# Conditioned low-rank mixing, grouped convolution and gated-LoRA FFN over batch pairs

A Trainium2 kernel in Tile, and a series of changes to it. Each change is traced through the code, then its result is given.

The kernel treats 128 batches as 64 pairs. For each pair PE mixes channels and DVE adds a low-rank update to `x`, the result goes through a DRAM tile into one of three `X` buffers for the grouped convolution, and two pairs at a time then pass a feed-forward product that needs seven half products in place of eight, plus a gated LoRA term. `condition` and `agg_all` compute per-batch weights; the first six pairs build their own (`attx`, `mv`, `bdx`) so that work can start before the DRAM copy is ready. Loads run on the SP, Activation and Pool queues, those of `x` into rotating pools (`xpool` with 8 slots, `xtp` with 3), while four PSUM banks of tag `bank` serve short results and four single-slot tags `pb0` to `pb3` hold the open products. `manual_schedule` over all five engines keeps the written order, and waits between engines follow from which tile each instruction reads or writes.

## The inputs

The reference program's inputs, by name, type and shape:

~~~text
x: float32 [128, 64, 1024]
cond_128: float32 [128, 128]
fside_S_0: float32 [64]
L0_cond_W0: float32 [128, 128]
L0_cond_b0: float32 [128]
L0_cond_W1: float32 [128, 128]
L0_cond_b1: float32 [128]
L0_cond_W2: float32 [128, 8]
L0_cond_b2: float32 [8]
L0_cond_weight: float32 [8, 64, 64, 1]
L0_cond_bias_k: float32 [8, 64]
L0_ffn_A: float32 [1024, 128]
L0_ffn_B: float32 [1024, 128]
L0_ffn_bias: float32 [1024]
L1_cond_weight: float32 [64, 16, 9]
L1_cond_c_weight: float32 [64, 128]
L1_ffn_W_up: float32 [1024, 1024]
L1_ffn_gate_w: float32 [4, 1024]
L1_ffn_expert_bias: float32 [4]
L1_ffn_lora_A: float32 [4, 8, 1024]
L1_ffn_lora_B: float32 [4, 1024, 8]
~~~

## The kernel

This version passes the check below.

~~~python
from contextlib import ExitStack
import numpy as np
import concourse.bass as bass
import concourse.tile as tile
from concourse import mybir
from concourse.masks import make_identity
from concourse._compat import with_exitstack
F32 = mybir.dt.float32
AF = mybir.ActivationFunctionType
ALU = mybir.AluOpType
AX = mybir.AxisListType
PSUM = bass.MemoryType.PSUM
P = 128
NB, CH, L = 128, 64, 1024
NPAIR = NB // 2
GP = 2
NG = NPAIR // GP
NC = L // P
Q = 8
GC = 16
NGC = CH // GC
BG = 2 * NGC
PAD = 4
E, R = 4, 8
ER = E * R
GL = E + ER
HC = NC // 2
N = 512
GT = 64
NX = 3
NBD = 3
FIRST = 6
PK = tuple(np.cumsum([0, P, P, 1, 1, P, 8, 8, CH, CH, E]).tolist())
@with_exitstack
def block(ctx: ExitStack, tc: tile.TileContext, a: dict, out: bass.AP):
    nc = tc.nc
    const = ctx.enter_context(tc.tile_pool(name="const", bufs=1))
    xpool = ctx.enter_context(tc.tile_pool(name="xpool", bufs=8))
    xtp = ctx.enter_context(tc.tile_pool(name="xtp", bufs=3))
    ps = ctx.enter_context(tc.tile_pool(name="ps", bufs=4, space=PSUM))
    psb = ctx.enter_context(tc.tile_pool(name="psb", bufs=1, space=PSUM))
    xbp = ctx.enter_context(tc.tile_pool(name="xbp", bufs=2))
    x1d = ctx.enter_context(tc.tile_pool(name="x1d", bufs=NX, space=bass.MemoryType.DRAM))
    bcp = ctx.enter_context(tc.tile_pool(name="bcp", bufs=3))
    z0p = ctx.enter_context(tc.tile_pool(name="z0p", bufs=2))
    cvp = ctx.enter_context(tc.tile_pool(name="cvp", bufs=1))
    ytp = ctx.enter_context(tc.tile_pool(name="ytp", bufs=2))
    sp = ctx.enter_context(tc.tile_pool(name="sp", bufs=2))
    sums = ctx.enter_context(tc.tile_pool(name="sums", bufs=1))
    tmp = ctx.enter_context(tc.tile_pool(name="tmp", bufs=1))
    dram = ctx.enter_context(tc.tile_pool(name="dram", bufs=1, space=bass.MemoryType.DRAM))
    ET = mybir.EngineType
    ctx.enter_context(tc.manual_schedule(engines={ET.PE, ET.Pool, ET.SP, ET.Activation, ET.DVE}))
    def bank(name):
        return ps.tile([P, 512], F32, tag="bank", name=name)
    def loaded(name, shape, src=None, tag=None, eng=nc.sync):
        t = const.tile(shape, F32, tag=tag or name, name=name)
        eng.dma_start(t, a[name] if src is None else src)
        return t
    ident = const.tile([P, P], F32, name="ident")
    make_identity(nc, ident)
    xs, xts, bds, bcs = {}, {}, {}, {}
    def load_x(pr, eng=nc.gpsimd):
        xts[pr] = xtp.tile([P, NC, P], F32, tag="xt", name=f"xt{pr}")
        xs[pr] = xpool.tile([P, L], F32, tag="x", name=f"x{pr}")
        eng.dma_start(xts[pr], a["xt"][pr])
        eng.dma_start(xs[pr], a["x"][pr])
    BD = []
    for i in range(NBD):
        t = const.tile([P, GP, 2, CH], F32, name=f"bd{i}")
        nc.vector.memset(t, 0.0)
        BD.append(t)
    pk = const.tile([P, PK[-1]], F32, name="pk")
    nc.sync.dma_start(pk[:, : PK[4]], a["pk"][:, : PK[4]])
    nc.sync.dma_start(pk[:, PK[4] :], a["pk"][:, PK[4] :])
    condT, w0, b0, b1, w1, w2, b2, cwT, fs, ebias = (pk[:, f:t] for f, t in zip(PK, PK[1:]))
    warm = const.tile([P, 1], F32, name="warm")
    nc.vector.memset(warm, 0.0)
    nc.scalar.activation(warm, warm, AF.Gelu)
    bk = loaded("bias_k", [8, CH])
    bt = loaded("B", [P, NC, P])
    load_x(0, nc.sync)
    at = loaded("AT", [P, L])
    wk = loaded("wk", [P, 8, 2, CH], eng=nc.scalar)
    fbias = loaded("ffn_bias", [P, L], a["ffn_bias"].unsqueeze(0).partition_broadcast(P), eng=nc.scalar)
    W = {}
    def load_w(name, eng):
        pool = tmp if name == "12" else const
        W[name] = pool.tile([P, HC, N], F32, tag="tmp" if name == "12" else f"w{name}", name=f"w{name}")
        eng.dma_start(W[name], a[f"w{name}"])
    def w_sums():
        for name, x, y, op in (
            ("T1", "12", "11", ALU.subtract),
            ("T2", "22", "T1", ALU.subtract),
            ("T3", "22", "12", ALU.subtract),
            ("-T4", "21", "T2", ALU.subtract),
        ):
            W[name] = const.tile([P, HC, N], F32, name=f"w{name}")
            nc.vector.tensor_tensor(W[name], W[x], W[y], op)
    X = []
    for i in range(NX):
        t = cvp.tile([P, BG, P + 1], F32, tag=f"X{i}", name=f"X{i}")
        nc.gpsimd.memset(t[0 : P // 2, :, 0:1], 0.0)
        nc.gpsimd.memset(t[P // 2 : P, :, P : P + 1], 0.0)
        X.append(t)
    att = const.tile([P, 4, 32], F32, name="att")
    nc.gpsimd.memset(att, 0.0)
    ones = const.tile([P, P], F32, name="ones")
    nc.gpsimd.memset(ones, 1.0)
    rank = const.tile([P, E], F32, name="rank")
    for e in range(E):
        nc.gpsimd.memset(rank[:, e : e + 1], float(E - e))
    sel = const.tile([P, FIRST, CH, 2], F32, name="sel")
    nc.vector.tensor_copy(
        sel,
        ident[:, : 2 * FIRST].rearrange("p (t b) -> p t b", b=2).unsqueeze(2).to_broadcast([P, FIRST, CH, 2]),
    )
    fold = const.tile([P, GL], F32, name="fold")
    nc.vector.tensor_tensor(fold, ident[:, :GL], ident[:, GT : GT + GL], ALU.add)
    aggd = dram.tile([NB, CH, CH], F32, name="aggd")
    smalld = dram.tile([NB, 2, CH], F32, name="smalld")
    def load_cond(g):
        if g * GP >= FIRST:
            bds[g] = BD[g % NBD]
            for b in range(2):
                nc.sync.dma_start(
                    bds[g].rearrange("(r two) t b o -> two r t b o", two=2)[b, :, :, b, :],
                    aggd.rearrange("(t two) r o -> two r t o", two=2)[b, :, g * GP : (g + 1) * GP],
                )
        bcs[g] = bcp.tile([P, GP, 2, 2, CH], F32, tag="bc", name=f"bc{g}")
        nc.sync.dma_start(
            bcs[g].rearrange("p t b k o -> p (t b k o)"),
            smalld[2 * g * GP : 2 * (g + 1) * GP]
            .rearrange("b k o -> (b k o)")
            .unsqueeze(0)
            .partition_broadcast(P),
        )
    def mlp(w, h, b, name):
        p = bank(f"p{name}")
        nc.tensor.matmul(p[:, :NB], w, h, start=True, stop=True)
        o = const.tile([P, NB], F32, tag=name, name=name)
        nc.scalar.activation(o, p[:, :NB], AF.Gelu, bias=b)
        return o
    def condition():
        h = mlp(w1, mlp(w0, condT, b0, "h0"), b1, "h1")
        p = bank("plogit")
        nc.tensor.matmul(p[:, :8], h, w2, start=True, stop=True)
        lg = const.tile([P, 8], F32, name="lg0")
        nc.vector.tensor_tensor(lg, p[:, :8], b2, ALU.add)
        nmx = const.tile([P, 1], F32, name="nmx")
        nc.vector.tensor_reduce(nmx, lg, AX.X, ALU.max, negate=True)
        ex = const.tile([P, 8], F32, name="ex")
        nc.scalar.activation(ex, lg, AF.Exp, bias=nmx)
        sm = const.tile([P, 1], F32, name="sm")
        nc.vector.tensor_reduce(sm, ex, AX.X, ALU.add)
        rs = const.tile([P, 1], F32, name="rs")
        nc.vector.reciprocal(rs, sm)
        nc.vector.tensor_scalar(att[:, :, :8], ex.unsqueeze(1).to_broadcast([P, 4, 8]), rs, None, ALU.mult)
    def turn_att():
        p = bank("pattT")
        nc.tensor.transpose(p[:, :P], att.rearrange("p j k -> p (j k)"), ident)
        nc.scalar.copy(attT, p[:, :P])
    bred = const.tile([P, P], F32, name="bred")
    def b_sums():
        p = bank("pbsum")
        nc.tensor.matmul(p[:8, :P], ones[:, :8], bred, start=True, stop=True)
        nc.tensor.matmul(p[:, P : P + 1], bred, ones[:, :1], start=True, stop=True)
        nc.scalar.copy(bs8, p[:8, :P])
        nc.scalar.copy(bsum, p[:, P : P + 1])
    attx, bdx, mv = {}, {}, {}
    def own_att(pr):
        p = bank(f"pattx{pr}")
        nc.tensor.matmul(p[:, :8], sel[:, pr].rearrange("p o b -> p (o b)"), att[:, 0, :8], start=True, stop=True)
        attx[pr] = const.tile([P, 8], F32, name=f"attx{pr}")
        nc.vector.tensor_copy(attx[pr], p[:, :8])
    def own_bias(pr):
        mv[pr] = const.tile([8, 2, CH], F32, name=f"mv{pr}")
        for b in range(2):
            nc.scalar.activation(mv[pr][:, b], bk, AF.Copy, scale=attT[:8, 2 * pr + b : 2 * pr + b + 1])
    def own_bd(pr):
        bdx[pr] = const.tile([P, 2, CH], F32, name=f"bdx{pr}")
        for k in range(8):
            w = attx[pr][:, k : k + 1]
            if k == 0:
                nc.vector.tensor_scalar(bdx[pr], wk[:, k], w, None, ALU.mult)
            else:
                nc.vector.scalar_tensor_tensor(bdx[pr], wk[:, k], w, bdx[pr], ALU.mult, ALU.add)
    def own(pr):
        own_att(pr)
        own_bias(pr)
        own_bd(pr)
    bs8 = const.tile([8, P], F32, name="bs8")
    attT = const.tile([P, NB], F32, name="attT")
    bsum = const.tile([P, 1], F32, name="bsum")
    def condition_rest():
        p = bank("psmall")
        nc.tensor.matmul(p[:, :CH], attT[:8, :], bk, start=True, stop=True)
        nc.tensor.matmul(p[:, CH : 2 * CH], condT, cwT, start=True, stop=True)
        small = const.tile([NB, 2, CH], F32, name="small")
        nc.scalar.copy(small[:, 0], p[:, :CH])
        nc.vector.tensor_tensor(small[:, 1], p[:, CH : 2 * CH], fs, ALU.add)
        return small
    def agg_all():
        for h in range(2):
            agg = tmp.tile([NB, 4, 512], F32, tag="tmp", name=f"agg{h}")
            ps4 = [bank(f"pagg{h}_{j}") for j in range(4)]
            for j in range(4):
                rows = slice(32 * j, 32 * (j + 1))
                nc.tensor.matmul(ps4[j], attT[rows, :], wa[rows, h], start=True, stop=True)
            for j in range(4):
                if j % 2:
                    nc.scalar.copy(agg[:, j], ps4[j])
                else:
                    nc.vector.tensor_copy(agg[:, j], ps4[j])
            nc.sync.dma_start(
                aggd.rearrange("b i o -> b (i o)").rearrange("b (j h n) -> h b j n", j=4, h=2)[h], agg
            )
    xbs, z0s, yts, opened = {}, {}, {}, {}
    def layer0_in(pr):
        xt = xts.pop(pr)
        pxb = bank(f"pxb{pr}")
        for c in range(NC):
            nc.tensor.matmul(pxb[:, :P], xt[:, c, :], bt[:, c, :], start=(c == 0), stop=(c == NC - 1))
        xb = xbp.tile([P, P], F32, tag="xb", name=f"xb{pr}")
        nc.scalar.copy(xb, pxb[:, :P])
        xbs[pr] = xb
    def layer0_mix(pr):
        g, t = pr // GP, pr % GP
        own = pr < FIRST
        pz = bank(f"pz{pr}")
        bd = bdx[pr] if own else bds[g][:, t]
        nc.tensor.matmul(pz[:, :P], xbs.pop(pr), bd.rearrange("p b o -> p (b o)"), start=True, stop=not own)
        z0 = z0p.tile([P, P], F32, tag="z0", name=f"z0_{pr}")
        to = z0.rearrange("k (o b) -> k b o", b=2)
        pzv = pz[:, :P].rearrange("k (b o) -> k b o", b=2)
        if own:
            nc.tensor.matmul(pz[:, :P], bs8, mv[pr].rearrange("k b o -> k (b o)"), start=False, stop=True)
            nc.scalar.copy(to, pzv)
        else:
            nc.vector.scalar_tensor_tensor(to, bcs[g][:, t, :, 0, :], bsum, pzv, ALU.mult, ALU.add)
        z0s[pr] = z0
    def layer0_out(pr, cond=None):
        x, z0 = xs[pr], z0s.pop(pr)
        xt = X[pr % NX]
        d = x1d.tile([Q, P, P], F32, tag="x1d", name=f"x1d{pr}")
        dv = d.rearrange("q (c g) m -> (q c) g m", g=BG)
        h = P // 2
        for hf in range(2):
            cols = slice(hf * 512, (hf + 1) * 512)
            qs = slice(hf * Q // 2, (hf + 1) * Q // 2)
            pd = bank(f"pd{pr}_{hf}")
            nc.tensor.matmul(pd, z0, at[:, cols], start=True, stop=True)
            nc.vector.tensor_tensor(x[:, cols], pd, x[:, cols], ALU.add)
            nc.sync.dma_start(
                d[qs].rearrange("q r m -> r q m"), x[:, cols].rearrange("r (q m) -> r q m", m=P)
            )
        if cond is not None:
            nc.sync.dma_start(smalld, cond)
        nc.sync.dma_start(xt[h:, :, :P], dv[:h])
        nc.sync.dma_start(xt[:h, :, 1 : P + 1], dv[h:])
    def conv(pr, batches=(0, 1)):
        xt = X[pr % NX]
        if pr % 2 == 0 and 0 in batches:
            yts[pr // 2] = ytp.tile([P, Q, 2, P], F32, tag="yt", name=f"yt{pr // 2}")
        yt = yts[pr // 2][:, :, pr % 2]
        for b in batches:
            pc = bank(f"pc{pr}_{b}")
            for g in range(NGC):
                for s in range(2):
                    nc.tensor.matmul(
                        pc[:, g * P : (g + 1) * P],
                        xt[:, 2 * g + b, s : s + P],
                        ws[:, g, s, :],
                        start=(s == 0),
                        stop=(s == 1),
                    )
            nc.vector.tensor_tensor(
                yt.rearrange("m q (o g two) -> m two g q o", two=2, g=NGC)[:, b],
                pc.rearrange("m (g q o) -> m g q o", g=NGC, q=Q),
                bcs[pr // GP][:, pr % GP, b, 1, :]
                .rearrange("m (g o) -> m g o", g=NGC)
                .unsqueeze(2)
                .to_broadcast([P, NGC, Q, GC]),
                ALU.add,
            )
    def product(to, yt, w, first=True):
        for c in range(HC):
            nc.tensor.matmul(
                to, yt[:, c], w[:, c], start=first and c == 0, stop=c == HC - 1, skip_group_check=not first
            )
    def halves(d):
        yt = yts[d]
        return [[yt[:, h * HC : (h + 1) * HC, t] for h in range(2)] for t in range(2)]
    def ffn_a(d):
        opened[d] = [psb.tile([P, N], F32, tag=f"pb{i}", name=f"pb{i}_{d}") for i in range(4)]
        product(opened[d][0], halves(d)[0][0], W["11"])
        v = sums.tile([P, N], F32, tag="v", name=f"v{d}")
        nc.scalar.copy(v, opened[d][0])
        return v
    def ffn_sums(d):
        (a0, a1), (b0, b1) = halves(d)
        s = [sums.tile([P, HC, P], F32, tag=f"s{i}", name=f"s{i}_{d}") for i in range(4)]
        nc.gpsimd.tensor_tensor(s[0], b0, b1, ALU.add)
        nc.gpsimd.tensor_tensor(s[1], s[0], a0, ALU.subtract)
        nc.gpsimd.tensor_tensor(s[2], a0, b0, ALU.subtract)
        nc.gpsimd.tensor_tensor(s[3], a1, s[1], ALU.subtract)
        return s
    def gate_in(d):
        yt = yts[d]
        pg = bank(f"pg{d}")
        for c in range(NC):
            rows = slice(c % 2 * GT, (c % 2 + 1) * GT)
            nc.tensor.matmul(
                pg[rows, : 2 * P],
                gl[:, c, :],
                yt[:, c].rearrange("p t r -> p (t r)"),
                start=c < 2,
                stop=c >= NC - 2,
            )
        zg = sp.tile([P, 2, P], F32, tag="zg", name=f"zg{d}")
        nc.scalar.copy(zg.rearrange("p t r -> p (t r)"), pg[:, : 2 * P])
        return zg
    def gate(d, zg):
        pt = bank(f"pgt{d}")
        for t in range(2):
            nc.tensor.matmul(pt[:, t * GL : (t + 1) * GL], zg[:, t], fold, start=True, stop=True)
        pv = pt[:, : 2 * GL].rearrange("p (t c) -> p t c", t=2)
        lg = sp.tile([P, 2, E], F32, tag="lg", name=f"lg{d}")
        nc.vector.tensor_tensor(lg, pv[:, :, :E], ebias.unsqueeze(1).to_broadcast([P, 2, E]), ALU.add)
        mx = sp.tile([P, 2], F32, tag="mx", name=f"mx{d}")
        nc.vector.tensor_reduce(mx, lg, AX.X, ALU.max)
        sc = sp.tile([P, 2, E], F32, tag="sc", name=f"sc{d}")
        nc.vector.tensor_tensor(sc, lg, mx.unsqueeze(2).to_broadcast([P, 2, E]), ALU.is_equal)
        nc.vector.tensor_tensor(sc, sc, rank.unsqueeze(1).to_broadcast([P, 2, E]), ALU.mult)
        ms = sp.tile([P, 2], F32, tag="ms", name=f"ms{d}")
        nc.vector.tensor_reduce(ms, sc, AX.X, ALU.max)
        oh = sp.tile([P, 2, E], F32, tag="oh", name=f"oh{d}")
        nc.vector.tensor_tensor(oh, sc, ms.unsqueeze(2).to_broadcast([P, 2, E]), ALU.is_equal)
        zm = sp.tile([P, 2, 2, E, R], F32, tag="zm", name=f"zm{d}")
        for h in range(2):
            nc.vector.tensor_tensor(
                zm[:, :, h],
                pv[:, :, E:].rearrange("p t (e r) -> p t e r", e=E),
                oh.unsqueeze(3).to_broadcast([P, 2, E, R]),
                ALU.mult,
            )
        return zm
    def turn(d, zm):
        p = bank(f"pzt{d}")
        nc.tensor.transpose(p[:, :P], zm.rearrange("p t h e r -> p (t h e r)"), ident)
        zt = sp.tile([P, P], F32, tag="zt", name=f"zt{d}")
        nc.scalar.copy(zt, p[:, :P])
        return zt
    def ffn(d, v, s):
        (a0, a1), (b0, b1) = halves(d)
        p = opened.pop(d)
        xa, xb = xs.pop(2 * d), xs.pop(2 * d + 1)
        lo, hi = slice(0, N), slice(N, L)
        zg = gate_in(d)
        if d:
            product(p[0], a1, W["21"], False)
        product(p[1], s[1], W["T2"])
        u2 = sums.tile([P, N], F32, tag="u2", name=f"u2_{d}")
        nc.vector.tensor_tensor(u2, p[1], v, ALU.add)
        zm = gate(d, zg)
        product(p[2], s[2], W["T3"])
        u3 = sums.tile([P, N], F32, tag="u3", name=f"u3_{d}")
        nc.vector.tensor_tensor(u3, p[2], u2, ALU.add)
        nc.gpsimd.tensor_tensor(xa[:, hi], xa[:, hi], u2, ALU.add)
        nc.gpsimd.tensor_tensor(xb[:, lo], xb[:, lo], u2, ALU.add)
        nc.gpsimd.tensor_tensor(xb[:, hi], xb[:, hi], u3, ALU.add)
        zt = turn(d, zm)
        product(p[3], s[0], W["T1"])
        nc.vector.tensor_tensor(xb[:, hi], p[3], xb[:, hi], ALU.add)
        product(p[2], b1, W["-T4"], False)
        product(p[3], s[3], W["22"], False)
        del yts[d]
        last = bank(f"pl{d}")
        for j, to in enumerate((p[0], p[3], p[2], last)):
            rows = slice(j * ER, (j + 1) * ER)
            nc.tensor.matmul(to, zt[rows, :], lb[rows, :], start=j == 3, stop=True, skip_group_check=j < 3)
        for x, cols, part in ((xa, lo, p[0]), (xa, hi, p[3]), (xb, lo, p[2]), (xb, hi, last)):
            nc.vector.tensor_tensor(x[:, cols], part, x[:, cols], ALU.add)
            if part is p[3]:
                nc.sync.dma_start(out[2 * d], xa)
        nc.sync.dma_start(out[2 * d + 1], xb)
    def add_fbias(pr, eng):
        eng.tensor_tensor(xs[pr], xs[pr], fbias, ALU.add)
    def layer0(pr, conved=None):
        if pr < NPAIR:
            layer0_in(pr)
        if conved is not None:
            conv(conved, (0,))
        if pr < NPAIR:
            layer0_mix(pr)
        if conved is not None:
            conv(conved, (1,))
        if pr < NPAIR:
            layer0_out(pr)
    condition()
    nc.vector.tensor_reduce(bred, bt.rearrange("p c k -> p k c"), AX.X, ALU.add)
    ws = loaded("ws", [P, NGC, 2, P], eng=nc.scalar)
    own_att(0)
    turn_att()
    own_bias(0)
    layer0_in(0)
    b_sums()
    own_bd(0)
    add_fbias(0, nc.vector)
    layer0_mix(0)
    load_w("11", nc.scalar)
    small = condition_rest()
    layer0_out(0, small)
    load_cond(0)
    load_x(1, nc.sync)
    load_w("21", nc.sync)
    load_x(2, nc.sync)
    gl = loaded("gl", [P, NC, GT])
    lb = loaded("lb", [P, N])
    own(1)
    own(2)
    add_fbias(1, nc.gpsimd)
    load_w("12", nc.gpsimd)
    load_w("22", nc.gpsimd)
    add_fbias(2, nc.gpsimd)
    load_x(3)
    add_fbias(3, nc.gpsimd)
    conv(0)
    own(3)
    v = ffn_a(0)
    layer0(1)
    load_cond(1)
    product(opened[0][0], halves(0)[0][1], W["21"], False)
    layer0(2)
    layer0(3)
    conv(1)
    w_sums()
    load_x(4)
    load_x(5)
    wa = loaded("wa", [P, 2, 512], tag="wk", eng=nc.gpsimd)
    for d in range(NPAIR // 2):
        pairs = [pr for pr in (2 * d + 4, 2 * d + 5) if pr < NPAIR]
        if d:
            v = ffn_a(d)
        else:
            own(4)
            own(5)
        s = ffn_sums(d)
        if pairs:
            load_cond(d + 2)
        for pr in pairs:
            add_fbias(pr, nc.gpsimd)
        ffn(d, v, s)
        if d == 0:
            agg_all()
        for t in range(2):
            if 2 * d + 6 + t < NPAIR:
                load_x(2 * d + 6 + t)
            if 2 * d + 2 < NPAIR:
                layer0(2 * d + 4 + t, 2 * d + 2 + t)
def _by_rows(v):
    v = v.reshape(2, NGC, GC, *v.shape[2:])
    return np.moveaxis(v, (2, 1, 0), (0, 1, 2)).reshape(P, *v.shape[3:])
def _by_channel(w, axis):
    return np.take(w, np.arange(CH).reshape(NGC, GC).T.ravel(), axis)
def _phased(w):
    return w.reshape(*w.shape[:-1], P, Q).swapaxes(-1, -2).reshape(w.shape)
def _rows(w):
    n = w.shape[0]
    return _phased(w).T.reshape(Q, P, n).transpose(1, 0, 2)
def _taps(w):
    ws = np.zeros((Q, GC, NGC, 2, Q, GC), w.dtype)
    for g in range(NGC):
        own = w[g * GC : (g + 1) * GC]
        for s in range(2):
            for p in range(Q):
                for q in range(Q):
                    k = Q * s + p - q
                    if 0 <= k < w.shape[2]:
                        ws[p, :, g, s, q, :] = own[:, :, k].T
    return ws.reshape(P, NGC, 2, P)
def kernel(**inputs):
    import concourse.bacc as bacc
    from concourse.bass_utils import run_bass_kernel_spmd
    i = {k: np.asarray(v) for k, v in inputs.items()}
    x = _phased(np.stack([_by_rows(i["x"][2 * t : 2 * t + 2]) for t in range(NPAIR)]))
    w = _by_channel(_by_channel(i["L0_cond_weight"][..., 0], 1), 2).transpose(2, 0, 1)[..., None]
    wup = _phased(_rows(i["L1_ffn_W_up"]))
    lora_b = _phased(i["L1_ffn_lora_B"].transpose(0, 2, 1).reshape(ER, L))
    lora_a = i["L1_ffn_lora_A"].reshape(ER, L)
    arrays = {
        "x": x,
        "xt": x.reshape(NPAIR, P, NC, P).transpose(0, 3, 2, 1),
        "pk": np.concatenate(
            [
                i["cond_128"].T,
                i["L0_cond_W0"],
                i["L0_cond_b0"][:, None],
                i["L0_cond_b1"][:, None],
                i["L0_cond_W1"],
                i["L0_cond_W2"],
                np.tile(i["L0_cond_b2"], (P, 1)),
                i["L1_cond_c_weight"].T,
                np.tile(i["fside_S_0"], (P, 1)),
                np.tile(i["L1_ffn_expert_bias"], (P, 1)),
            ],
            1,
        ),
        "wk": np.stack(
            [np.pad(w, ((0, 0),) * 3 + ((b, 1 - b),)) for b in range(2)], 1
        ).reshape(P, 8, CH, 2).swapaxes(2, 3),
        "wa": np.pad(
            w[..., 0].swapaxes(0, 1).reshape(8, 4, 1024).swapaxes(0, 1), ((0, 0), (0, 24), (0, 0))
        ).reshape(P, 2, 512),
        "bias_k": _by_channel(i["L0_cond_bias_k"], 1),
        "AT": _phased(i["L0_ffn_A"].T),
        "B": _rows(i["L0_ffn_B"].T),
        "ffn_bias": _phased(i["L0_ffn_bias"]),
        "ws": _taps(i["L1_cond_weight"]),
        "gl": np.pad(_rows(np.concatenate([i["L1_ffn_gate_w"], lora_a])), ((0, 0), (0, 0), (0, GT - GL))),
        **{
            f"w{h + 1}{k + 1}": wup[:, h * HC : (h + 1) * HC, k * N : (k + 1) * N]
            for h in range(2)
            for k in range(2)
        },
        "lb": np.concatenate([lora_b[:, :N], lora_b[:, N:]] * 2),
    }
    arrays = {k: np.ascontiguousarray(v) for k, v in arrays.items()}
    nc = bacc.Bacc("TRN2", target_bir_lowering=False, num_devices=1)
    aps = {
        k: nc.dram_tensor(f"in_{k}", v.shape, mybir.dt.from_np(v.dtype), kind="ExternalInput").ap()
        for k, v in arrays.items()
    }
    out = nc.dram_tensor("out", (NPAIR, P, L), F32, kind="ExternalOutput").ap()
    with tile.TileContext(nc) as tc:
        block(tc, aps, out)
    r = run_bass_kernel_spmd(nc, [{f"in_{k}": v for k, v in arrays.items()}], core_ids=[0])
    got = r.results[0]["out"].reshape(NPAIR, GC, NGC, 2, Q, P)
    return np.ascontiguousarray(got.transpose(0, 3, 2, 1, 5, 4)).reshape(NB, CH, L)
~~~

## The check

Each version is built for the chip and then run in the instruction-level simulator with its race detector on. The run must end, and the outputs must be finite and agree with the reference within bounds. A version can fail by a data race (a PSUM bank conflict among them), a semaphore race, a deadlock, NaN or inf, wrong values, a read of memory that it has not written, or a refusal by the build. The simulator fills memory that was never written with NaN and refuses most reads of bytes that still belong to an earlier tile. Tile gives a tile its slot at its first write; tiles of one tag take their slots in the order in which the code first writes them, while other ready work may be reordered; a deadlock over slots is found when the kernel is built.

## Change 1, to the kernel above

~~~diff
--- before.py
+++ after.py
@@ -449,6 +449,8 @@
         if pairs:
             load_cond(d + 2)
         for pr in pairs:
+            if pr + 2 < NPAIR:
+                load_x(pr + 2)
             add_fbias(pr, nc.gpsimd)
         ffn(d, v, s)
         if d == 0:
~~~

The loop now calls `load_x(pr + 2)` before `add_fbias(pr, nc.gpsimd)`, while the later `load_x(2 * d + 6 + t)` stays, so most pairs are loaded twice. Two things are to be checked: whether the early `xt` tiles can get `xtp` slots while the current pairs' tiles await `layer0_in`, and whether `add_fbias` and `layer0_out` use the same, last loaded `xs[pr]`.

`xtp` has 3 slots. In trip `d = 0` pairs 4 and 5 hold two until `layer0_in(4)` and `layer0_in(5)`; `layer0_in(3)`, before the loop, frees the third, and the early tile of pair 6 takes it. The later `load_x(2 * d + 6 + t)` rebinds `xts[6]` before its pop, so the early tile's only access is its own DMA, and the slot returns when that DMA ends. Pair 7's early tile takes this slot and gives it back the same way. In later trips `layer0_in` of pair 2d + 3, one trip back, frees the third slot, so no early load waits for `ffn(d, v, s)`.

Both guards admit pairs 6 to 63, so every early `xs[pr]` is rebound. Trip `d` calls `add_fbias` on pairs 2d + 4 and 2d + 5, last bound after the previous trip's `ffn`, or before the loop for 4 and 5. `layer0_out` in trip `d` looks up the same key and finds the bias added once. Six live tiles and two early ones fill the 8 slots of `xpool`.

Verdict: it passes the check.

Result: the version passed the check.

## Change 2, to the kernel above

~~~diff
--- before.py
+++ after.py
@@ -185,10 +185,6 @@
                 nc.vector.tensor_scalar(bdx[pr], wk[:, k], w, None, ALU.mult)
             else:
                 nc.vector.scalar_tensor_tensor(bdx[pr], wk[:, k], w, bdx[pr], ALU.mult, ALU.add)
-    def own(pr):
-        own_att(pr)
-        own_bias(pr)
-        own_bd(pr)
     bs8 = const.tile([8, P], F32, name="bs8")
     attT = const.tile([P, NB], F32, name="attT")
     bsum = const.tile([P, 1], F32, name="bsum")
@@ -416,24 +412,24 @@
     load_w("21", nc.sync)
     load_x(2, nc.sync)
     gl = loaded("gl", [P, NC, GT])
+    load_w("22", nc.sync)
+    load_w("12", nc.sync)
     lb = loaded("lb", [P, N])
-    own(1)
-    own(2)
+    for pr in range(1, FIRST):
+        own_att(pr)
+        own_bias(pr)
+        own_bd(pr)
     add_fbias(1, nc.gpsimd)
-    load_w("12", nc.gpsimd)
-    load_w("22", nc.gpsimd)
     add_fbias(2, nc.gpsimd)
     load_x(3)
     add_fbias(3, nc.gpsimd)
     conv(0)
-    own(3)
     v = ffn_a(0)
     layer0(1)
     load_cond(1)
-    product(opened[0][0], halves(0)[0][1], W["21"], False)
     layer0(2)
+    conv(1)
     layer0(3)
-    conv(1)
     w_sums()
     load_x(4)
     load_x(5)
@@ -442,9 +438,6 @@
         pairs = [pr for pr in (2 * d + 4, 2 * d + 5) if pr < NPAIR]
         if d:
             v = ffn_a(d)
-        else:
-            own(4)
-            own(5)
         s = ffn_sums(d)
         if pairs:
             load_cond(d + 2)
~~~

The change runs the `own_*` steps for pairs 1 to 5 in one early loop, loads `w22` and `w12` on `nc.sync`, moves `conv(1)` before `layer0(3)`, and removes the early `W["21"]` product. Two things are to be checked: whether `conv(1)` finds `X[1]` and `bcs[0]` complete at its new place, and whether `opened[0][0]` receives the `W["21"]` product before it is read out.

`conv(1)` reads `X[1]` and `bcs[0]`, since 1 // 2 = 0. The two DMAs that end `layer0_out(1)` fill `X[1]`, and `layer0(1)` stands above the new place; `layer0(2)` fills `X[2]`, and the next writer of `X[1]` is `layer0_out(4)`, inside the loop. `bcs[0]` is written by `load_cond(0)`, after `nc.sync.dma_start(smalld, cond)`. The reads are ordered after these writes, so this place holds.

`ffn_a(0)` opens `opened[0][0]` with 4 matmuls: chunks 0 to 3 of `yts[0]` against `W["11"]`. Chunks 4 to 7 belong to `W["21"]`. The line that issued them for pair 0 is deleted, and `ffn` still guards its own with `if d:`, which is false at `d = 0`. The only other matmul into `p[0]` is the LoRA one with `j` equal to 0. DVE then adds `p[0]` into `xa[:, lo]`, and `out[0]` is stored. Half of the 1024-term sum is missing from 512 of the columns of batches 0 and 1, so these outputs are wrong.

Verdict: it gives wrong values.

Result: the version gave wrong values.

~~~text
output 0 (128, 64, 1024): relative error 6.180e-02 (under 2e-2 is asked for); farthest at (1, 39, 96): 14.313060760498047 for 102.51226806640625
~~~

## Change 3, to the kernel above

~~~diff
--- before.py
+++ after.py
@@ -185,10 +185,6 @@
                 nc.vector.tensor_scalar(bdx[pr], wk[:, k], w, None, ALU.mult)
             else:
                 nc.vector.scalar_tensor_tensor(bdx[pr], wk[:, k], w, bdx[pr], ALU.mult, ALU.add)
-    def own(pr):
-        own_att(pr)
-        own_bias(pr)
-        own_bd(pr)
     bs8 = const.tile([8, P], F32, name="bs8")
     attT = const.tile([P, NB], F32, name="attT")
     bsum = const.tile([P, 1], F32, name="bsum")
@@ -357,8 +353,7 @@
         xa, xb = xs.pop(2 * d), xs.pop(2 * d + 1)
         lo, hi = slice(0, N), slice(N, L)
         zg = gate_in(d)
-        if d:
-            product(p[0], a1, W["21"], False)
+        product(p[0], a1, W["21"], False)
         product(p[1], s[1], W["T2"])
         u2 = sums.tile([P, N], F32, tag="u2", name=f"u2_{d}")
         nc.vector.tensor_tensor(u2, p[1], v, ALU.add)
@@ -416,24 +411,24 @@
     load_w("21", nc.sync)
     load_x(2, nc.sync)
     gl = loaded("gl", [P, NC, GT])
+    load_w("22", nc.sync)
+    load_w("12", nc.sync)
     lb = loaded("lb", [P, N])
-    own(1)
-    own(2)
+    for pr in range(1, FIRST):
+        own_att(pr)
+        own_bias(pr)
+        own_bd(pr)
     add_fbias(1, nc.gpsimd)
-    load_w("12", nc.gpsimd)
-    load_w("22", nc.gpsimd)
     add_fbias(2, nc.gpsimd)
     load_x(3)
     add_fbias(3, nc.gpsimd)
     conv(0)
-    own(3)
     v = ffn_a(0)
     layer0(1)
     load_cond(1)
-    product(opened[0][0], halves(0)[0][1], W["21"], False)
     layer0(2)
+    conv(1)
     layer0(3)
-    conv(1)
     w_sums()
     load_x(4)
     load_x(5)
@@ -442,9 +437,6 @@
         pairs = [pr for pr in (2 * d + 4, 2 * d + 5) if pr < NPAIR]
         if d:
             v = ffn_a(d)
-        else:
-            own(4)
-            own(5)
         s = ffn_sums(d)
         if pairs:
             load_cond(d + 2)
~~~

The change groups the `own_*` steps, loads `w22` and `w12` on `nc.sync`, moves `conv(1)` before `layer0(3)`, and makes `ffn` issue the `W["21"]` product for every `d`. Two things are to be checked: whether `p[0]` for `d = 0` takes that product exactly once and after `v` is copied, and whether `conv(1)` finds `X[1]` and `bcs[0]` complete.

The early `product` line is gone, and `ffn` issues `product(p[0], a1, W["21"], False)` without a condition, so each trip has it once. `ffn_a(0)` opens `p[0]` with 4 matmuls of `W["11"]`, the first with `start=True`, and `nc.scalar.copy(v, opened[0][0])` reads the bank. The 4 matmuls of `W["21"]` stand later in the code and write the bytes which that copy reads, so they wait for it. All have `start=False`; the Trainium skill's page "PSUM — Partial Sum Buffer" says that such a matmul adds where an earlier one set the bit. `pb0` has a bank of its own, so no other `start` clears it. `a1`, chunks 4 to 7 of `yts[0]`, stays until `del yts[d]`, further down.

`conv(1)` reads `X[1]`, filled by the two DMAs that end `layer0_out(1)`; the next writer is `layer0_out(4)`, since 4 % 3 = 1, in the loop. `bcs[0]` comes from `load_cond(0)` and, with `bufs=3`, gives way to `load_cond(3)` in trip 1. The `own_*` steps read `wk` before `wa` takes its slot.

Verdict: it passes the check.

Result: the version passed the check.

## Change 4, on top of change 3

~~~diff
--- before.py
+++ after.py
@@ -53,8 +53,8 @@
     ctx.enter_context(tc.manual_schedule(engines={ET.PE, ET.Pool, ET.SP, ET.Activation, ET.DVE}))
     def bank(name):
         return ps.tile([P, 512], F32, tag="bank", name=name)
-    def loaded(name, shape, src=None, tag=None, eng=nc.sync):
-        t = const.tile(shape, F32, tag=tag or name, name=name)
+    def loaded(name, shape, src=None, pool=const, eng=nc.sync):
+        t = pool.tile(shape, F32, tag=name, name=name)
         eng.dma_start(t, a[name] if src is None else src)
         return t
     ident = const.tile([P, P], F32, name="ident")
@@ -426,13 +426,14 @@
     v = ffn_a(0)
     layer0(1)
     load_cond(1)
+    product(opened[0][0], halves(0)[0][1], W["21"], False)
     layer0(2)
+    layer0(3)
     conv(1)
-    layer0(3)
     w_sums()
     load_x(4)
     load_x(5)
-    wa = loaded("wa", [P, 2, 512], tag="wk", eng=nc.gpsimd)
+    wa = loaded("wa", [P, 2, 512], eng=nc.gpsimd)
     for d in range(NPAIR // 2):
         pairs = [pr for pr in (2 * d + 4, 2 * d + 5) if pr < NPAIR]
         if d:
@@ -441,13 +442,13 @@
         if pairs:
             load_cond(d + 2)
         for pr in pairs:
+            if pr + 2 < NPAIR:
+                load_x(pr + 2)
             add_fbias(pr, nc.gpsimd)
         ffn(d, v, s)
         if d == 0:
             agg_all()
         for t in range(2):
-            if 2 * d + 6 + t < NPAIR:
-                load_x(2 * d + 6 + t)
             if 2 * d + 2 < NPAIR:
                 layer0(2 * d + 4 + t, 2 * d + 2 + t)
 def _by_rows(v):
~~~

The change gives `wa` its own tag, moves later `load_x` calls ahead of `ffn`, puts `conv(1)` after `layer0(3)`, and issues a `W["21"]` product before `layer0(2)`. Two things are to be checked: whether the new placements find room, `xt7` in `xtp` before `layer0_in(4)` and `wa` in SBUF, and whether `opened[0][0]` receives the `W["21"]` product exactly once.

`xt4`, `xt5` and `xt6` hold the 3 slots of `xtp`, and with the later loads gone each has a reader. The DMA of `xt7` waits on Pool for `layer0_in(4)`, which PE reaches after `ffn` of trip 0. There `product(p[3], s[3], W["22"], False)` waits for the DVE read of `p[3]`, which waits for the Pool add into `xb[:, hi]`, queued behind that DMA. The circle is a fault, but slots are dealt out when `tile.TileContext(nc)` exits, after `block` has closed its pools.

`wa` no longer shares the 4,096 bytes of `wk`. `const` comes to 105,920 bytes per partition: seven 8,192-byte matrices, six 4,096-byte tiles, 24,000 of smaller ones. `xpool` through `sums` add 100,768. Of the about 208 KiB (224 − 16 KiB) on the Trainium skill's page "SBUF — State Buffer", about 6,100 bytes remain, and `tmp` needs 8,192. This is met first.

`opened[0][0]` also takes the `W["21"]` product twice, at the new line and in `ffn`, 8 matmuls for 4; only a run would show that.

Verdict: the build refuses it.

Result: the version was refused by the build.

~~~text
ValueError: Not enough space for pool "tmp" with 8 kb per partition, max_allocated=0 in MemoryType.SB. There was 6 kb per partition left
  Pool allocated at kernel.py:50
  line 529, in kernel: block(tc, aps, out)
~~~

## Change 5, on top of change 3

~~~diff
--- before.py
+++ after.py
@@ -53,8 +53,8 @@
     ctx.enter_context(tc.manual_schedule(engines={ET.PE, ET.Pool, ET.SP, ET.Activation, ET.DVE}))
     def bank(name):
         return ps.tile([P, 512], F32, tag="bank", name=name)
-    def loaded(name, shape, src=None, tag=None, eng=nc.sync):
-        t = const.tile(shape, F32, tag=tag or name, name=name)
+    def loaded(name, shape, src=None, pool=const, eng=nc.sync):
+        t = pool.tile(shape, F32, tag=name, name=name)
         eng.dma_start(t, a[name] if src is None else src)
         return t
     ident = const.tile([P, P], F32, name="ident")
@@ -432,7 +432,7 @@
     w_sums()
     load_x(4)
     load_x(5)
-    wa = loaded("wa", [P, 2, 512], tag="wk", eng=nc.gpsimd)
+    wa = loaded("wa", [P, 2, 512], eng=nc.gpsimd)
     for d in range(NPAIR // 2):
         pairs = [pr for pr in (2 * d + 4, 2 * d + 5) if pr < NPAIR]
         if d:
@@ -441,6 +441,8 @@
         if pairs:
             load_cond(d + 2)
         for pr in pairs:
+            if pr + 2 < NPAIR:
+                load_x(pr + 2)
             add_fbias(pr, nc.gpsimd)
         ffn(d, v, s)
         if d == 0:
~~~

The change gives `wa` its own tag instead of `wk`'s, and adds `load_x(pr + 2)` before `add_fbias` while the later `load_x` calls stay. Two things are to be checked: whether the early `xt` tiles can get `xtp` slots before `layer0_in` reads the current pairs' tiles, and whether all pools fit in SBUF with `wa` and `wk` both allocated in `const`.

`xtp` has 3 slots, two held by the `xt` tiles of pairs 2d + 4 and 2d + 5 and one freed by the earlier `layer0_in` of pair 2d + 3. Both early tiles pass through that slot in turn: the later `load_x` rebinds `xts` before any read, so an early tile needs its slot only until its own DMA ends. This place closes.

`wa` under `tag=name` stands beside `wk` in `const`, each 4,096 bytes per partition. That pool holds seven 8,192-byte matrices (57,344), the tiles `wk`, `wa`, `B`, `AT`, `ffn_bias` and `ws` (24,576) and 24,000 bytes of smaller ones: 105,920. `xpool` (32,768), `xtp` (12,288), `xbp`, `bcp` and `z0p` (8,192 together), `cvp` (12,384), `ytp` (16,384), `sp` (4,416) and `sums` (14,336) add 100,768.

The Trainium skill's page "SBUF — State Buffer" gives 224 KiB less 16 KiB of descriptor scratch, about 208 KiB. That leaves about 6,100 bytes when `tmp`, the last SBUF pool, asks for its `[P, HC, N]` slot of 8,192. The build cannot place it.

Verdict: the build refuses it.

Result: the version was refused by the build.

~~~text
ValueError: Not enough space for pool "tmp" with 8 kb per partition, max_allocated=0 in MemoryType.SB. There was 6 kb per partition left
  Pool allocated at kernel.py:50
  line 530, in kernel: block(tc, aps, out)
~~~
